# Graph layer: normalised nodes, edge ReLU network, mean by destination node

A Trainium2 kernel in raw Bass, and a series of changes to it. Each change is traced through the code, then its result is given.

The kernel builds two node tables, `p_table` and `q_table`, and forms ReLU(p[src] + q[dst]) for each edge, sums it by destination, multiplies by W2 and divides by the edge count. Edges are handled in quads of 512 and couples of two quads: the GPSIMD queue gathers `p` rows into a ring of 28 slots, the tensor engine spreads `q` rows into `z`, the vector engine adds the two, the scalar engine applies the ReLU, and the tensor engine sums by destination through `member` into `u_bank`. The first `Q0` quads are not gathered; one-hot matmuls count their edges per destination and source, and the counts weight the products of those few dense nodes. Five instruction streams run side by side, all but the GPSIMD one round by round, and only the written semaphore waits order one engine against another. A second path, `general`, stands beside `fast`.

## The inputs

The reference program's inputs, by name, type and shape:

~~~text
x: float32 [12500, 64]
src: int32 [200000]
dst: int32 [200000]
L0_gnn_W1: float32 [128, 128]
L0_gnn_b1: float32 [128]
L0_gnn_W2: float32 [128, 64]
L0_gnn_b2: float32 [64]
~~~

## The kernel

This version passes the check below. Parts that the changes do not touch are left out, as marked.

~~~python
import math
from contextlib import ExitStack
import concourse.bass as bass
from concourse import mybir
F32 = mybir.dt.float32
BF16 = mybir.dt.bfloat16
I32 = mybir.dt.int32
ALU = mybir.AluOpType
U16 = mybir.dt.uint16
ACT = mybir.ActivationFunctionType
AX = mybir.AxisListType
NODES, FEAT, HID, EDGES = 12500, 64, 128, 200000
EPS = 1e-5
NP = 125
NT = NODES // NP
PAIRS = NT // 2
SPLIT = 112
UNIT = 4
UNITS = -(-PAIRS // UNIT)
LOADS = (0, 1, 3, 6, 9, UNITS)
STAGES, HS = 4, 2
WIN = 128
QE = 512
QUADS = -(-EDGES // QE)
FULL = EDGES // QE
REST = EDGES - FULL * QE
CHUNKS = -(-EDGES // 128)
QT = -(-QUADS // 128)
RAW, RAW_A = 10, 6
SLOTS, RING = 36, 28
AHEAD_LEAST, AHEAD_STEP = 8, 48
WINDOWS = 8
COUNTS = 16
Q0 = 26
COUPLES = -(-(QUADS - Q0) // 2)
GROUP_SIZES = ((126, 4), (320, 2), (QT * 128, 1))
def groups():
    first, sizes = Q0, []
    for to, size in GROUP_SIZES:
        while first < min(to, QUADS):
            sizes.append(range(first, min(first + size, QUADS)))
            first += size
    return sizes
GROUPS = groups()
GROUP = [None] * Q0 + [i for i, quads in enumerate(GROUPS) for _ in quads]
def couple(m):
    return range(Q0 + 2 * m, min(Q0 + 2 * m + 2, QUADS))
def couple_of(n):
    return (n - Q0) // 2
BLOCKS = []
# ... lines 51 to 55 left out
BLOCK = [k for m in range(COUPLES) for k, groups_k in enumerate(BLOCKS) if GROUP[Q0 + 2 * m] in groups_k]
BLOCK_END = [couple_of(GROUPS[groups_k[-1]][-1]) for groups_k in BLOCKS]
PARTS = [sorted({GROUP[n] for n in couple(m)}) for m in range(COUPLES)]
def parts_to(m):
    return sum(len(p) for p in PARTS[:m])
def groups_to(k):
    return sum(len(p) for p in BLOCKS[:k])
FAR = 255.0
PAD = 65535
MOST = NODES // WIN + 2
ACOLS = 12800
BT = 4
BATCHES = NT // BT
LATE = 4
RISE = NODES / (EDGES / QE) ** 2
# ... lines 71 to 77 left out
MEAN_BLOCK = [min(BLOCK[couple_of(last_quad(b))] + 1, len(BLOCKS) - 1) for b in range(BATCHES)]
BEFORE, AFTER = 0.75, 1.75
def near(n):
    first = math.ceil(RISE * max(n - BEFORE, 0) ** 2 - 1 - 0.01)
    return range(max(first, 0), math.floor(RISE * (n + AFTER) ** 2 + 0.01) + 1)
DENSE = max(near(n)[-1] for n in range(Q0)) + 1
NC = 4 * Q0
HIGH_DIGITS = -(-NODES // 512)
PER_GROUP = 125 // HIGH_DIGITS
DGROUPS = -(-DENSE // PER_GROUP)
TALLIES = [(i, 4 * n + c) for i in range(DGROUPS) for n in range(Q0) for c in range(4)
           if near(n)[0] < PER_GROUP * (i + 1) and near(n)[-1] >= PER_GROUP * i]
TALLY_FIRST = [min(p for p, (i, _) in enumerate(TALLIES) if i == k) for k in range(DGROUPS)]
TALLY_LAST = [max(p for p, (i, _) in enumerate(TALLIES) if i == k) for k in range(DGROUPS)]
ROUND_TALLIES, TALLY_ROUND, TALLY_PLACES = 5, 3, 10
def tallies(m):
    first = ROUND_TALLIES * (m - TALLY_ROUND)
    return range(max(first, 0), max(min(first + ROUND_TALLIES, len(TALLIES)), 0))
def tally_round(p):
    return TALLY_ROUND + p // ROUND_TALLIES
SPAN = 1024
SPANS = -(-NODES // SPAN)
TAIL = NODES - SPAN * (SPANS - 1)
BUFFERS = 6
PRODUCT_ROUND = tally_round(len(TALLIES) - 1) + 7
SPAN_ROUNDS = [10] * (SPANS - 1) + [5]
SPAN_FIRST = [PRODUCT_ROUND + sum(SPAN_ROUNDS[:k]) for k in range(SPANS)]
PRODUCT_LAST = PRODUCT_ROUND + sum(SPAN_ROUNDS) - 1
SPREAD_FROM = PRODUCT_ROUND
MEMBER_FROM = PRODUCT_ROUND
def products_in(m):
    for k in range(SPANS):
        if 0 <= m - SPAN_FIRST[k] < SPAN_ROUNDS[k]:
            r, of = m - SPAN_FIRST[k], SPAN_ROUNDS[k]
            return [(k, d) for d in range(DENSE * r // of, DENSE * (r + 1) // of)]
    return []
def span_of(k):
    return SPAN if k < SPANS - 1 else TAIL
MEAN_AT_OF = [BLOCK_END[k] + 2 for k in MEAN_BLOCK]
# ... lines 117 to 120 left out
ORDER = sorted(range(BATCHES), key=lambda b: MEAN_AT_OF[b])
MEAN_AT = [MEAN_AT_OF[b] for b in ORDER]
assert len(set(MEAN_AT)) == BATCHES
STORED = (0, 4, 8, 12, 16, 20, 23, 24, BATCHES)
STORES = sorted((1 + max(ORDER.index(b) for b in range(first, to)), first, to) for first, to in zip(STORED, STORED[1:]))
def gnn_kernel(nc, x, src, dst, W1, b1, W2, b2, out):
    p_table = nc.dram_tensor("p_table", [NODES, HID], F32).ap()
    q_table = nc.dram_tensor("q_table", [NODES + WIN, HID], F32).ap()
    rel_table = nc.dram_tensor("rel_table", [QT * 128, QE], BF16).ap()
    tally_table = nc.dram_tensor("tally_table", [DGROUPS * PER_GROUP * HIGH_DIGITS, 512], U16).ap()
    ctx = ExitStack()
    with ctx:
        def sb(name, shape, dt=F32):
            return ctx.enter_context(nc.sbuf_tensor(name, shape, dt))
        def sem(name):
            return ctx.enter_context(nc.semaphore(name))
        def sems(names):
            return [sem(n) for n in names.split()]
# ... lines 139 to 161 left out
        NE = QT * QE
        ZERO_DVE, ZERO_ACT = (2 * NE, 2 * NE + 3800), (2 * NE + 3800, 2 * NE + 6600)
# ... lines 164 to 186 left out
        P_AT, UNIT_COLS = RAW * 512, 2 * UNIT * HID
        HT_AT = SLOTS * 512 - PAIRS * NP
        RAW_AT = HT_AT - 4 * RAW * FEAT
        HT_SLOT, RAW_SLOT = HT_AT // 512, RAW_AT // 512
        p_stage = [slots[0:NP, P_AT + k * UNIT_COLS:P_AT + (k + 1) * UNIT_COLS] for k in range(STAGES)]
        ht = slots[:, HT_AT:HT_AT + PAIRS * NP].rearrange("p (b n) -> p b n", n=NP)
        raw_h = slots[:, RAW_AT:RAW_AT + 4 * RAW * FEAT].rearrange("p (j f) -> p j f", f=FEAT)
        def above_ring(at, words, dt):
            at += RING * 512
            return slots[:, at:at + words].bitcast(dt)
        low_digits = slots[:, RING * 512:RING * 512 + 512]
        low_hot = [above_ring(512 + 256 * k, 256, BF16) for k in range(TALLY_PLACES)]
        high_hot = [above_ring(3072 + 64 * k, 64, BF16)[:, 0:125] for k in range(TALLY_PLACES)]
        tally_stage = above_ring(3712, 256, U16)[0:125, :]
        q_dense = above_ring(3712, 128, F32)[0:DENSE, :]
        tally_row = [above_ring(512 * k, 512, U16) for k in range(BUFFERS)]
        product = [above_ring(512 * k, 512, BF16) for k in range(BUFFERS)]
        p_rows = above_ring(3072, 1024, F32).rearrange("p (j h) -> p j h", h=HID)
        parts_d = norms[:, 0:SPANS * DENSE].rearrange("p (d k) -> p d k", k=SPANS)
        digit_i, digit, src_of_edge = (norms[:, NC * k:NC * (k + 1)] for k in range(3))
        high_key, low_key = (norms[:, SPANS * DENSE + NC * k:SPANS * DENSE + NC * (k + 1)] for k in range(2))
        added, by_count = (norms[:, SPANS * DENSE + DENSE * k:SPANS * DENSE + DENSE * (k + 1)] for k in range(2))
        minus_q = norms[:, 1020:1020 + DENSE]
        edges_d, of_node = norms[0:125, 1081:1081 + DGROUPS], norms[0:125, 1095:1095 + PER_GROUP]
        assert 3 * NC <= SPANS * DENSE and SPANS * DENSE + 2 * NC <= 1020 and DENSE <= min(61, NC) and DGROUPS <= 14
        work = sb("work", [128, STAGES * UNIT_COLS + 512])
        q_stage = [work[0:NP, k * UNIT_COLS:(k + 1) * UNIT_COLS] for k in range(STAGES)]
        raw_t = rows_b[:, :].bitcast(F32).rearrange("p (n k e) -> p n k e", n=2, k=4)
        spans_i = work[0:1, STAGES * UNIT_COLS:STAGES * UNIT_COLS + 512].bitcast(I32)
        w1_flat = w1[:, :, :, :].rearrange("p a b h -> p (a b h)")
        qw = [(work if k < 4 else w1_flat)[:, HID * (k % 4):HID * (k % 4 + 1)] for k in range(WINDOWS)]
# ... lines 218 to 220 left out
        z_all = [ctx.enter_context(nc.psum_tensor(f"z{i}", [128, 1024], F32)) for i in range(2)]
        single = [ctx.enter_context(nc.psum_tensor(f"bank{i}", [128, 512], F32))[:, :] for i in (2, 3, 6, 7)]
# ... lines 223 to 274 left out
        def pairs(tiles):
            return tiles.rearrange("p (b j) f -> p b (j f)", j=2)
        def columns_of(table, t):
            return table[:, 512 * t:512 * (t + 1)].rearrange("e (q c) -> e c q", c=4)
        def tile_of(b):
            return b[:, :].rearrange("e (c q) -> e c q", c=4)
        def edges_of(table, t):
            if t == 0:
                return table[:, t, :].rearrange("q (e c) -> q c e", c=4)
            return table[:, t, :].rearrange("q (c e) -> q c e", c=4)
        def chunks_of(n):
            return CHUNKS - 4 * n if n == QUADS - 1 else 4
        def unit_pairs(u):
            return min(UNIT, PAIRS - UNIT * u)
        def banks_of(u):
            return -(-unit_pairs(u) // 2)
        def banks_to(u):
            return sum(banks_of(k) for k in range(u))
        def all_out(k):
            return 32 * len(range(k, UNITS, STAGES))
        def slot(n):
            return (n - Q0) % RING
        def fars_to(m):
            return max(m - SPREAD_FROM, 0) + max(m - MEMBER_FROM, 0)
        def chunks_in(m):
            return sum(chunks_of(n) for n in couple(m))
        def rows_of_p(m):
            k = slot(Q0 + 2 * m)
            return g[:, k:k + 2, :].rearrange("p k c -> p (k c)")[:, 0:HID * chunks_in(m)]
        def rows_landed(m):
            rounds, k = divmod(m, RING // 2)
            return 128 * (rounds - (2 * k < RAW)) + 16 * chunks_in(m)
        def first_nodes(eng, n):
            _, nodes = nc.values_load_multi_w_load_instructions(
                base_i[0:1, n:min(n + 8, QUADS)], engines=[eng.engine], min_val=0, max_val=NODES - 1,
                skip_runtime_bounds_check_because="dst holds nodes")
            return nodes
# ... lines 312 to 318 left out
        def window_start(eng, low_n, j):
            return nc.s_assert_within(eng.snap(low_n + j * WIN), 0, NODES - 1, skip_runtime_bounds_check_because=
                                      "the quad's windows start at or below its largest dst")
        def first_rows_in(eng):
            eng.wait_ge(raw_p_done, RAW)
            for k in range(RAW // 2, RING // 2):
                eng.wait_ge(gathered[k], 128)
# ... lines 326 to 395 left out
            def store_tallies(i):
                sp.wait_ge(tally_staged, i + 1)
                at = i * PER_GROUP * HIGH_DIGITS
                sp.dma_start(tally_table[at:at + PER_GROUP * HIGH_DIGITS, :], tally_stage).then_inc(tally_out, 16)
# ... lines 400 to 419 left out
            def dense(m):
                if m == TALLY_ROUND - 3:
                    sp.dma_start(q_dense, q_table[0:DENSE, :]).then_inc(q_dense_in, 16)
                for i in range(DGROUPS):
                    if m == tally_round(TALLY_LAST[i]) + 6:
                        store_tallies(i)
                if m == PRODUCT_ROUND:
                    load_p_rows(0)
                for k, d in products_in(m - 2):
                    load_tallies(DENSE * k + d, k, d)
                for k in range(1, SPANS):
                    if m == SPAN_FIRST[k - 1] + 4:
                        load_p_rows(k)
            def fast():
                stores = 0
                sp.wait_ge(rel_out, 16)
                for m in range(COUPLES):
                    if m % 2 == 0:
                        load_rows(m // 2)
                    for n in couple(m):
                        if (n - Q0) % 8 == 0:
                            firsts = first_nodes(sp, n)
                        if n == GROUPS[GROUP[n]][0]:
                            load_window(GROUP[n], firsts[(n - Q0) % 8])
                    dense(m)
                    if m == MEAN_AT[STORES[stores][0] - 1] + 7:
                        store_means(stores)
                        stores += 1
                while stores < len(STORES):
                    store_means(stores)
                    stores += 1
# ... lines 451 to 462 left out
        def _(pool):
            nc.gpsimd.memset(ident[:, :], 0.0).then_inc(idents, 1)
            pool.wait_ge(idents, 1)
            nc.gpsimd.affine_select(out=ident[:, :], in_=ident[:, :], compare_op=ALU.not_equal, fill=1.0,
                                    base=0, pattern=[[-1, 128]], channel_multiplier=1).then_inc(idents, 1)
            nc.gpsimd.iota(columns[:, :], pattern=[[1, WIN]], base=0, channel_multiplier=0,
                           allow_small_or_imprecise_dtypes=True).then_inc(consts, 1)
            nc.gpsimd.iota(rows_f[:, :], pattern=[[0, 1]], base=0, channel_multiplier=1,
                           allow_small_or_imprecise_dtypes=True).then_inc(consts, 1)
            nc.gpsimd.iota(shift[:, :], pattern=[[WIN, MOST]], base=0, channel_multiplier=0,
                           allow_small_or_imprecise_dtypes=True).then_inc(consts, 1)
            pool.wait_ge(idx_in, 16)
            for n in range(RAW):
# ... lines 476 to 481 left out
            def gather(n):
                r = n - Q0
                if r == RAW or n % 128 == 0:
                    pool.wait_ge(src_table, n // 128 + 1)
                if r == RAW_SLOT:
                    pool.wait_ge(raw_psum, RAW // 2)
                if r == HT_SLOT:
                    pool.wait_ge(q_psum, UNITS)
                if r >= RING and r % 4 == 0:
                    ahead = max(AHEAD_LEAST, RING - 4 * ((r - RING) // AHEAD_STEP))
                    pool.wait_ge(u_psum, (r - ahead) // 2 + 2)
                for j in range(chunks_of(n)):
                    nc.gpsimd.indirect_dma_start(
                        out=g[:, slot(n), j * HID:(j + 1) * HID], out_offset=None, in_=p_table,
                        in_offset=bass.IndirectOffsetOnAxis(ap=src_e[:, 4 * n + j:4 * n + j + 1], axis=0))\
                        .then_inc(gathered[slot(n) // 2], 16)
            def fast():
                for n in range(Q0 + RING, QUADS):
                    gather(n)
# ... lines 501 to 514 left out
        def _(act):
            nc.scalar.preload_act_table(ACT.Sqrt)
            act.wait_ge(w1_zero, 1)
            for half in (0, 1):
                act.dma_start(w1[FEAT * half:FEAT * (half + 1), half, :, :],
                              W1.rearrange("(a f) h -> f a h", a=2)).then_inc(w_in, 16)
            act.dma_start(b1_all[:, :], b1.rearrange("(o h) -> o h", o=1).to_broadcast([NP, HID])).then_inc(b1_in, 16)
            act.dma_start(w2[:, :], W2).then_inc(w2_in, 16)
            act.wait_ge(fold_done, 1)
            act.dma_start(fold[FEAT:FEAT + 1, 0:FEAT], b2.rearrange("(o f) -> o f", o=1)).then_inc(b2_in, 16)
            act.wait_ge(zeroed, 1)
            def no_sums(at, to):
                nc.scalar.copy(sums[:, at:to], zeros[0:FEAT + 1, 0:1].to_broadcast([FEAT + 1, to - at]))\
                    .then_inc(v_zero, 1)
            no_sums(*ZERO_ACT)
            act.wait_ge(eps_there, 1)
            def root_of(n, rows, to):
                act.wait_ge(m2_done, n + 1)
                nc.scalar.activation(to, to, ACT.Sqrt, bias=eps[0:rows, :], scale=1.0 / FEAT).then_inc(std_done, 1)
            def load_root(n):
                s = slice(2 * UNIT * LOADS[n], min(2 * UNIT * LOADS[n + 1], NT))
                root_of(n, NP, var[:, s])
# ... lines 537 to 548 left out
            def src_of(t, b):
                act.wait_ge(src_psum, t + 1)
                nc.scalar.copy(columns_of(src_e, t), tile_of(b)).then_inc(src_table, 1)
# ... lines 552 to 561 left out
            def raw_t_of(r):
                act.wait_ge(raw_psum, r + 1)
                if r >= 2:
                    act.wait_ge(raw_p_psum, 2 * (r - 1))
                nc.scalar.activation(raw_t[:, r % 2, :, :], h_bank[r % 2][:, :].rearrange("p (k e) -> p k e", k=4),
                                     ACT.Relu).then_inc(raw_turned, 1)
            def raw_p_of(n):
                act.wait_ge(raw_p_psum, n + 1)
                nc.scalar.copy(g[:, n, :], bank[6 + n % 2][:, :]).then_inc(raw_p_done, 1)
            root_of(len(LOADS) - 1, 128, r_var[:, 0:4 * RAW_A])
            for r in range(RAW // 2):
# ... lines 573 to 578 left out
                src_of(t, bank[6 + t % 2])
            no_sums(ZERO_ACT[1], ACOLS)
            act.wait_ge(dst_psum, QT)
            act.wait_ge(row_table, QT)
            no_sums(0, 2 * NE)
            def spread_of(m):
                act.wait_ge(rows_there[m // 2 % 2], 16 * (m // 4 + 1))
                at, w = 2 * QE * (m % 2), 128 * chunks_in(m)
                nc.scalar.activation(spreads[m % 2][:, 0:w], rows_of[m // 2 % 2][:, at:at + w], ACT.Abs,
                                     bias=rows_f[:, :], scale=-1.0).then_inc(far_done, 1)
                act.wait_ge(far_done, fars_to(m) + 1)
                at = 0
                for k, i in enumerate(PARTS[m]):
                    w = 128 * sum(chunks_of(n) for n in couple(m) if GROUP[n] == i)
                    j = (parts_to(m) + k) % COUNTS
                    to = spreads[m % 2][:, at:at + w]
                    nc.scalar.activation(to, to, ACT.Relu, bias=1.0, scale=-1.0, accum_out=count[:, j:j + 1])\
                        .then_inc(spread_done, 1)
                    at += w
            def members_of(m):
                act.wait_ge(u_psum, m - 1)
                for c in range(8):
                    last = nc.scalar.activation(member[:, m % 2, c, :], columns[:, :], ACT.Abs,
                                                bias=rel_e[:, NC + 8 * m + c:NC + 8 * m + c + 1], scale=-1.0)
                last.then_inc(far_done, 1)
                act.wait_ge(far_done, fars_to(m + 1))
                to = member[:, m % 2, :, :]
                nc.scalar.activation(to, to, ACT.Relu, bias=1.0, scale=-1.0)
            def relu(m):
                act.wait_ge(z_done, m + 1)
                nc.scalar.activation(rows_of_p(m), rows_of_p(m), ACT.Relu).then_inc(r_done, 1)
            def copy_sums(k):
                w = WIN * len(BLOCKS[k])
                act.wait_ge(u_psum, BLOCK_END[k] + 1)
                nc.scalar.copy(sums_u[:, k % 2, 0:w], u_bank[k % 2][:, 0:w]).then_inc(u_copied, 1)
            def far_low_of(p):
                if p >= TALLY_PLACES:
                    act.wait_ge(tallied, p - TALLY_PLACES + 1)
                j = TALLIES[p][1]
                nc.scalar.activation(low_hot[p % TALLY_PLACES], low_digits, ACT.Abs, bias=low_key[:, j:j + 1], scale=1.0)\
                    .then_inc(far_low_done, 1)
            def low_hot_of(p):
                act.wait_ge(far_low_done, p + 1)
                nc.scalar.activation(low_hot[p % TALLY_PLACES], low_hot[p % TALLY_PLACES], ACT.Relu, bias=1.0, scale=-1.0)\
                    .then_inc(low_hot_done, 1)
            def stage_tallies(i):
                act.wait_ge(tally_psum, i + 1)
                if i:
                    act.wait_ge(tally_out, 16 * i)
                nc.scalar.activation(tally_stage, tally_bank[i % 2][0:125, :], ACT.Copy,
                                     accum_out=edges_d[:, i:i + 1]).then_inc(tally_staged, 1)
            def dense(m):
                if m == TALLY_ROUND:
                    act.wait_ge(edge_keys, 10)
                    act.wait_ge(q_dense_psum, 1)
                for i in range(DGROUPS):
                    if m == tally_round(TALLY_LAST[i]) + 2:
                        stage_tallies(i)
                of = tallies(m)
                for p in of[0:1]:
                    far_low_of(p)
                for p in of:
                    if p + 1 in of:
                        far_low_of(p + 1)
                    low_hot_of(p)
            def fast():
                act.wait_ge(dst_table, QT)
                for m in range(COUPLES + 1):
                    if SPREAD_FROM <= m + 1 < COUPLES:
                        spread_of(m + 1)
                    if m < COUPLES:
                        relu(m)
                    if m >= 1 and m - 1 == BLOCK_END[BLOCK[m - 1]]:
                        copy_sums(BLOCK[m - 1])
                    if MEMBER_FROM <= m + 1 < COUPLES:
                        members_of(m + 1)
                    dense(m)
            def general():
                first_rows_in(act)
                def window_general(n, j, m):
                    act.wait_ge(m_turned, m)
                    nc.scalar.copy(spreads[0][:, 0:QE], turn_bank[:, :]).then_inc(m_spread, 1)
                    act.wait_ge(z_made, m)
                    nc.scalar.activation(g[:, 2, :], g[:, 1, :], ACT.Relu).then_inc(r_made, 1)
                    act.wait_ge(u_made, m)
                    nc.scalar.copy(sums_u[:, 0, 0:WIN], u_bank[0][:, 0:WIN]).then_inc(u_moved, 1)
# ... lines 665 to 667 left out
        def _(dve):
# ... lines 669 to 692 left out
            def load_tiles(n):
                return slice(2 * UNIT * LOADS[n], min(2 * UNIT * LOADS[n + 1], NT))
# ... lines 695 to 701 left out
            def load_scales(n):
                s = load_tiles(n)
                scales_of(n, two[:, s], var[:, s], rstd[:, s], shift_n[:, s])
# ... lines 705 to 803 left out
            dve.wait_ge(dense_range, 2)
            nc.vector.scalar_tensor_tensor(below, low[0:Q0, 0:1], 1.0, edge, ALU.add, ALU.is_lt).then_inc(dense_range, 1)
            dve.wait_ge(dense_range, 3)
            nc.vector.tensor_scalar(edge, rows_f[0:Q0, :], AFTER, 0.0, ALU.add, ALU.max).then_inc(dense_range, 1)
            dve.wait_ge(dense_range, 4)
            nc.vector.scalar_tensor_tensor(edge, edge, RISE, edge, ALU.mult, ALU.mult).then_inc(dense_range, 1)
            dve.wait_ge(dense_range, 5)
            nc.vector.tensor_tensor(above, edge, high[0:Q0, 0:1], ALU.is_lt).then_inc(dense_range, 1)
            dve.wait_ge(dense_range, 6)
            nc.vector.tensor_tensor(below, below, above, ALU.add).then_inc(dense_range, 1)
            dve.wait_ge(dense_range, 7)
            nc.vector.scalar_tensor_tensor(worst[0:Q0, 0:1], below, float(WIN), worst[0:Q0, 0:1],
                                           ALU.mult, ALU.add).then_inc(worst_done, 1)
            for t in range(QT):
                nc.vector.tensor_scalar(rel_q[:, t, :].rearrange("q (c e) -> q c e", c=4), edges_of(dst_f, t),
                                        low_group[:, t:t + 1], FAR, ALU.subtract, ALU.min).then_inc(row_table, 1)
            dve.wait_ge(span_psum, 2)
            nc.vector.tensor_copy(worst_i[:, :], bank[2][0:1, :]).then_inc(worst_done_i, 1)
# ... lines 822 to 825 left out
            for t in range(QT):
                dve.wait_ge(dst_psum, t + 1)
                w = base[:, 128 * t:128 * (t + 1)].rearrange("e (o q) -> e o q", o=1)
                nc.vector.tensor_tensor(columns_of(rel_e, t), tile_of(bank[t % 2]), w.to_broadcast([128, 4, 128]),
                                        ALU.subtract).then_inc(dst_table, 1)
            dve.wait_ge(src_table, QT)
            nc.vector.tensor_copy(columns_p, columns[:, :]).then_inc(columns_done, 1)
            for k in range(STAGES):
                dve.wait_ge(q_out[k], all_out(k))
            def spread_of(m):
                dve.wait_ge(rows_there[m // 2 % 2], 16 * (m // 4 + 1))
                at = 0
                for k, i in enumerate(PARTS[m]):
                    w = 128 * sum(chunks_of(n) for n in couple(m) if GROUP[n] == i)
                    row = 2 * QE * (m % 2) + at
                    j = (parts_to(m) + k) % COUNTS
                    nc.vector.tensor_scalar(spreads[m % 2][:, at:at + w], rows_of[m // 2 % 2][:, row:row + w], rows_f[:, :],
                                            0.0, ALU.is_equal, ALU.add, accum_out=count[:, j:j + 1]).then_inc(spread_done, 1)
                    at += w
            def members_of(m):
                if m >= 2:
                    dve.wait_ge(u_psum, m - 1)
                nc.vector.tensor_tensor(member[:, m % 2, :, :],
                                        columns_p.unsqueeze(1).to_broadcast([128, 8, WIN]),
                                        rel_e[:, NC + 8 * m:NC + 8 * m + 8].unsqueeze(2).to_broadcast([128, 8, WIN]),
                                        ALU.is_equal)
            def add_rows(m):
                dve.wait_ge(zq_done, m + 1)
                if 2 * m < RAW:
                    dve.wait_ge(raw_p_done, 2 * m + 2)
                else:
                    dve.wait_ge(gathered[slot(Q0 + 2 * m) // 2], rows_landed(m))
                nc.vector.tensor_tensor(rows_of_p(m), z[:, 0:HID * chunks_in(m)], rows_of_p(m), ALU.add)\
                    .then_inc(z_done, 1)
            def add_sums(k, firsts):
                dve.wait_ge(v_psum, k + 1)
                for j, i in enumerate(BLOCKS[k]):
                    if j:
                        dve.wait_ge(v_done, groups_to(k) + j)
                    v = sums[:, bass.ds(firsts[(GROUPS[i][0] - Q0) % 8], WIN)]
                    nc.vector.tensor_tensor(v, v, v_bank[:, WIN * j:WIN * (j + 1)], ALU.add).then_inc(v_done, 1)
            def means(i):
                b, k = ORDER[i], i % 2
                dve.wait_ge(o_psum, i + 1)
                if i >= 2:
                    dve.wait_ge(mean_done, i - 1)
                nc.vector.tensor_scalar(most[:, k, :], o[:, :, FEAT], 1.0, None, ALU.max).then_inc(most_done, 1)
                dve.wait_ge(most_done, i + 1)
                nc.vector.reciprocal(inverse[:, k, :], most[:, k, :]).then_inc(inverse_done, 1)
# ... lines 875 to 880 left out
            def edge_keys_of():
                nc.vector.tensor_scalar(digit_i.bitcast(I32), src_e[:, 0:NC], 9, None, ALU.arith_shift_right)\
                    .then_inc(edge_keys, 1)
                dve.wait_ge(edge_keys, 1)
                nc.vector.tensor_copy(digit, digit_i.bitcast(I32)).then_inc(edge_keys, 1)
                nc.vector.tensor_copy(src_of_edge, src_e[:, 0:NC]).then_inc(edge_keys, 1)
                dve.wait_ge(edge_keys, 3)
                nc.vector.scalar_tensor_tensor(high_key, rel_e[:, 0:NC], float(HIGH_DIGITS), digit, ALU.mult, ALU.add)\
                    .then_inc(edge_keys, 1)
                nc.vector.scalar_tensor_tensor(low_key, digit, 512.0, src_of_edge, ALU.mult, ALU.subtract)\
                    .then_inc(edge_keys, 1)
                for k in range(4):
                    nc.vector.tensor_scalar(low_digits[:, 128 * k:128 * (k + 1)], columns[:, :], float(128 * k), None, ALU.add)\
                        .then_inc(edge_keys, 1)
                nc.vector.tensor_reduce(of_node, ident[0:125, 0:125].rearrange("p (j a) -> p j a", a=HIGH_DIGITS), AX.X, ALU.add)\
                    .then_inc(edge_keys, 1)
            def high_hot_of(p):
                if p == 0:
                    dve.wait_ge(edge_keys, 5)
                if p >= TALLY_PLACES:
                    dve.wait_ge(tallied, p - TALLY_PLACES + 1)
                i, j = TALLIES[p]
                nc.vector.tensor_scalar(high_hot[p % TALLY_PLACES], columns_p[:, 0:125], high_key[:, j:j + 1],
                                        float(-PER_GROUP * HIGH_DIGITS * i), ALU.subtract, ALU.is_equal).then_inc(high_hot_done, 1)
            def product_of(i, k, d):
                dve.wait_ge(tally_in[i % BUFFERS], 16 * (i // BUFFERS + 1))
                dve.wait_ge(turned_done, k + 1)
                w = span_of(k)
                nc.vector.scalar_tensor_tensor(product[i % BUFFERS][:, 0:w], turned[:, 0:w], minus_q[:, d:d + 1],
                                               tally_row[i % BUFFERS][:, 0:w], ALU.max, ALU.mult,
                                               accum_out=parts_d[:, d, k:k + 1]).then_inc(product_done, 1)
            def dense(m):
                if m == TALLY_ROUND - 2:
                    edge_keys_of()
                if m == TALLY_ROUND:
                    dve.wait_ge(q_dense_psum, 1)
                    nc.vector.tensor_scalar(minus_q, tally_bank[1][:, 0:DENSE], -1.0, None, ALU.mult).then_inc(minus_q_done, 1)
                    dve.wait_ge(minus_q_done, 1)
                for k, d in products_in(m):
                    product_of(DENSE * k + d, k, d)
                if m == PRODUCT_LAST + 1:
                    dve.wait_ge(product_done, SPANS * DENSE)
                    nc.vector.tensor_reduce(added, parts_d, AX.X, ALU.add).then_inc(added_done, 1)
                    dve.wait_ge(edges_psum, 1)
                    nc.vector.tensor_tensor(by_count, minus_q, tally_bank[0][:, 0:DENSE], ALU.mult).then_inc(added_done, 1)
                    dve.wait_ge(added_done, 2)
                    nc.vector.tensor_tensor(by_count, added, by_count, ALU.subtract).then_inc(added_done, 1)
                if m == PRODUCT_LAST + 2:
                    dve.wait_ge(v_dense_psum, 1)
                    dve.wait_ge(v_done, groups_to(BLOCK[m - 2]))
                    nc.vector.tensor_tensor(sums[:, 0:DENSE], sums[:, 0:DENSE], tally_bank[1][0:FEAT + 1, 0:DENSE], ALU.add)\
                        .then_inc(dense_added, 1)
            def fast():
                spread_of(0)
                dve.wait_ge(dst_table, QT)
                dve.wait_ge(columns_done, 1)
                dve.wait_ge(windows, 1)
                dve.wait_ge(v_zero, 4)
                for m in range(COUPLES + 4):
                    if m + 1 < min(SPREAD_FROM, COUPLES):
                        spread_of(m + 1)
                    if m < COUPLES:
                        if m < MEMBER_FROM:
                            if m - 1 in MEAN_AT:
                                dve.wait_ge(o_psum, MEAN_AT.index(m - 1) + 1)
                            members_of(m)
                        for p in tallies(m):
                            high_hot_of(p)
                        add_rows(m)
                        dense(m)
                    if 2 <= m < COUPLES + 2:
                        if (m - 2) % 4 == 0:
                            firsts = first_nodes(dve, Q0 + 2 * (m - 2))
                        k = BLOCK[m - 2]
                        if m - 2 == BLOCK_END[k]:
                            add_sums(k, firsts)
                    for i in range(BATCHES):
                        if MEAN_AT[i] + 1 == m:
                            means(i)
            def general():
# ... lines 961 to 971 left out
                def window_general(n, j, m):
# ... lines 973 to 977 left out
                    for k in range(4):
                        last = nc.vector.tensor_scalar(member[:, 0, k, :], columns[:, :], shift[:, bass.ds(j, 1)],
                                                       rel_e[:, bass.ds(n * 4 + k, 1)], ALU.add, ALU.is_equal)
                    last.then_inc(m_made, 1)
                    dve.wait_ge(m_spread, m)
                    nc.vector.tensor_reduce(count[:, 0:1], spreads[0][:, 0:QE], AX.X, ALU.add).then_inc(counted, 1)
# ... lines 984 to 988 left out
                def quad_done(n):
                    dve.sem_inc(rows_used, 1)
# ... lines 991 to 996 left out
        def _(pe):
# ... lines 998 to 1070 left out
            pe.wait_ge(low_done, 1)
            pe.wait_ge(raw_turned, RAW // 2)
            for t in range(QT):
                last = nc.tensor.matmul(bank[0][:, 128 * t:128 * (t + 1)], low[:, t:t + 1].to_broadcast([128, 128]),
# ... lines 1075 to 1084 left out
            pe.wait_ge(dst_cast, 1)
            pe.wait_ge(base_done, 1 + len(GROUP_SIZES))
            turn_edges(dst_f, 0, bank[0], dst_psum)
            pe.wait_ge(span_done_i, 1)
# ... lines 1089 to 1094 left out
            pe.wait_ge(dst_table, QT)
            pe.wait_ge(src_table, QT)
            pe.wait_ge(worst_done_i, 1)
            def spread_q(m):
                pe.wait_ge(spread_done, parts_to(m + 1))
                if m:
                    pe.wait_ge(z_done, m)
                for n in couple(m):
                    i = GROUP[n]
                    if n == GROUPS[i][0]:
                        pe.wait_ge(window_in[i % WINDOWS], 16 * (i // WINDOWS + 1))
                    for c in range(chunks_of(n)):
                        at = 512 * (n % 2) + 128 * c
                        last = nc.tensor.matmul(z[:, at:at + HID], spreads[m % 2][:, at:at + 128],
                                                qw[i % WINDOWS], start=True, stop=True)
                last.then_inc(zq_done, 1)
            def sum_edges(m):
                pe.wait_ge(r_done, m + 1)
                k = BLOCK[m]
                for n in couple(m):
                    i = GROUP[n]
                    at = WIN * BLOCKS[k].index(i)
                    for c in range(chunks_of(n)):
                        last = nc.tensor.matmul(u_bank[k % 2][:, at:at + WIN], g[:, slot(n), HID * c:HID * (c + 1)],
                                                member[:, m % 2, 4 * (n % 2) + c, :], start=n == GROUPS[i][0] and c == 0,
                                                stop=n == GROUPS[i][-1] and c == chunks_of(n) - 1)
                last.then_inc(u_psum, 1)
            def turn_counts(parts, at):
                for j in parts:
                    nc.tensor.matmul(v_bank[FEAT:FEAT + 1, at:at + WIN], count[:, j % COUNTS:j % COUNTS + 1], ident[:, :],
                                     start=j == parts[0], stop=j == parts[-1])
            def times_w2(k):
                if k:
                    pe.wait_ge(v_done, groups_to(k))
                for j, i in enumerate(BLOCKS[k]):
                    parts = [parts_to(m) + p for m in range(COUPLES) for p, of in enumerate(PARTS[m]) if of == i]
                    turn_counts(parts, WIN * j)
                w = WIN * len(BLOCKS[k])
                pe.wait_ge(u_copied, k + 1)
                nc.tensor.matmul(v_bank[0:FEAT, 0:w], w2[:, :], sums_u[:, k % 2, 0:w],
                                 start=True, stop=True).then_inc(v_psum, 1)
            def turn_sums(i):
                b = ORDER[i]
# ... lines 1138 to 1142 left out
                    last = nc.tensor.matmul(o[:, j, :], sums[:, first:first + 2 * NP - 1:2], fold[:, :],
                                            start=True, stop=True)
                last.then_inc(o_psum, 1)
            def tally(p):
                i, j = TALLIES[p]
                pe.wait_ge(high_hot_done, p + 1)
                pe.wait_ge(low_hot_done, p + 1)
                if p == TALLY_FIRST[i]:
                    if i >= 2:
                        pe.wait_ge(tally_staged, i - 1)
                    else:
                        pe.wait_ge(minus_q_done, 1)
                last = nc.tensor.matmul(tally_bank[i % 2][0:125, :], high_hot[p % TALLY_PLACES], low_hot[p % TALLY_PLACES],
                                        start=p == TALLY_FIRST[i], stop=p == TALLY_LAST[i])
                last.then_inc(tallied, 1)
                if p == TALLY_LAST[i]:
                    pe.wait_ge(tallied, p + 1)
                    pe.sem_inc(tally_psum, 1)
            def turn_p(k):
                pe.wait_ge(p_rows_in, 16 * (k + 1) if k < SPANS - 1 else 16 * (k + 2))
                if k:
                    pe.wait_ge(product_done, DENSE * k)
                else:
                    pe.wait_ge(tally_staged, DGROUPS)
                for j in range(-(-span_of(k) // 128)):
                    rows = min(128, span_of(k) - 128 * j)
                    last = nc.tensor.transpose(turned[:, 128 * j:128 * j + rows], p_rows[0:rows, j, :], ident[0:rows, 0:rows])
                last.then_inc(turned_done, 1)
            def dense(m):
                if m == TALLY_ROUND - 1:
                    pe.wait_ge(q_dense_in, 16)
                    nc.tensor.transpose(tally_bank[1][:, 0:DENSE], q_dense, ident[0:DENSE, 0:DENSE]).then_inc(q_dense_psum, 1)
                for p in tallies(m - 1):
                    tally(p)
                for k in range(SPANS):
                    if m == SPAN_FIRST[k] - 1:
                        turn_p(k)
                if m == PRODUCT_LAST:
                    pe.wait_ge(product_done, SPANS * DENSE)
                    pe.wait_ge(edge_keys, 10)
                    for i in range(DGROUPS):
                        at, to = PER_GROUP * i, min(PER_GROUP * (i + 1), DENSE)
                        last = nc.tensor.matmul(tally_bank[0][:, at:to], edges_d[:, i:i + 1].to_broadcast([125, 128]),
                                                of_node[:, 0:to - at], start=True, stop=True)
                    last.then_inc(edges_psum, 1)
                if m == PRODUCT_LAST + 1:
                    pe.wait_ge(added_done, 3)
                    for i in range(DGROUPS):
                        at, to = PER_GROUP * i, min(PER_GROUP * (i + 1), DENSE)
                        nc.tensor.matmul(tally_bank[1][FEAT:FEAT + 1, at:to], edges_d[:, i:i + 1], of_node[:, 0:to - at],
                                         start=True, stop=True)
                    nc.tensor.matmul(tally_bank[1][0:FEAT, 0:DENSE], w2[:, :], by_count, start=True, stop=True)\
                        .then_inc(v_dense_psum, 1)
            def fast():
                spread_q(0)
                for m in range(COUPLES + 3):
                    if 2 <= m < COUPLES + 2 and m - 2 == BLOCK_END[BLOCK[m - 2]]:
                        times_w2(BLOCK[m - 2])
                    if 1 <= m <= COUPLES:
                        sum_edges(m - 1)
                    if m + 1 < COUPLES:
                        spread_q(m + 1)
                    dense(m)
                    for i in range(BATCHES):
                        if MEAN_AT[i] == m:
                            pe.wait_ge(v_done, groups_to(MEAN_BLOCK[ORDER[i]] + 1))
                            if ORDER[i] == 0:
                                pe.wait_ge(dense_added, 1)
                            turn_sums(i)
            def general():
                def window_general(n, j, m):
                    loads = pe.to_reg(m * 16)
                    pe.wait_ge(m_made, m)
                    for c in range(4):
                        last = nc.tensor.transpose(turn_bank[:, 128 * c:128 * (c + 1)], member[:, 0, c, :], ident[:, :])
# ... lines 1218 to 1232 left out
                    nc.tensor.matmul(v_bank[0:FEAT, 0:WIN], w2[:, :], sums_u[:, 0, 0:WIN],
                                     start=True, stop=True).then_inc(v_made, 1)
                items(pe, None, window_general)
                pe.wait_ge(all_added, 1)
# ... lines 1237 to 1239 left out
_INS = ["x", "src", "dst", "L0_gnn_W1", "L0_gnn_b1", "L0_gnn_W2", "L0_gnn_b2"]
def kernel(**inputs):
# ... lines 1242 to 1247 left out
    for name in _INS:
        a = _np.ascontiguousarray(inputs[name])
        arrays[f"in_{name}_dram"] = a
        args.append(nc.dram_tensor(f"in_{name}_dram", a.shape, _mybir.dt.from_np(a.dtype), kind="ExternalInput").ap())
    out = nc.dram_tensor("out_0_dram", [NODES, FEAT], F32, kind="ExternalOutput").ap()
# ... lines 1253 to 1256 left out
~~~

## The check

Each version is built for the chip and then run in the instruction-level simulator with its race detector on. The run must end, and the outputs must be finite and agree with the reference within bounds. A version can fail by a data race (a PSUM bank conflict among them), a semaphore race, a deadlock, NaN or inf, wrong values, a read of memory that it has not written, or a refusal by the build. The simulator fills memory that was never written with NaN and refuses most reads of bytes that still belong to an earlier tile.

## Change 1, to the kernel above

~~~diff
--- before.py
+++ after.py
@@ -27,7 +27,7 @@
 CHUNKS = -(-EDGES // 128)
 QT = -(-QUADS // 128)
 RAW, RAW_A = 10, 6
-SLOTS, RING = 36, 28
+SLOTS, RING = 36, 26
 AHEAD_LEAST, AHEAD_STEP = 8, 48
 WINDOWS = 8
 COUNTS = 16
@@ -487,7 +487,7 @@
                     pool.wait_ge(raw_psum, RAW // 2)
                 if r == HT_SLOT:
                     pool.wait_ge(q_psum, UNITS)
-                if r >= RING and r % 4 == 0:
+                if r >= RING and (r - RING) % 4 == 0:
                     ahead = max(AHEAD_LEAST, RING - 4 * ((r - RING) // AHEAD_STEP))
                     pool.wait_ge(u_psum, (r - ahead) // 2 + 2)
                 for j in range(chunks_of(n)):
~~~

The edit shortens the gather ring from 28 slots to 26 and counts the phase of the `u_psum` wait in `gather` from `RING`. Two things are to be checked: whether each `u_psum` wait covers all four quads whose slots the following gathers overwrite, and whether the `above_ring` buffers, now 1024 words lower, are written only after the last reads of `ht` beneath them.

`gather` now waits at `r` = 26, 30, 34 and so on. The next four gathers write the slots that quads `r - 26` to `r - 23`, counted from `Q0`, held: couple `(r - 26) // 2` and its successor. With `ahead` = 26 the wait asks `u_psum` for `(r - 26) // 2 + 2`, just those couples, and `sum_edges` increments it on a couple's last reading matmul. A smaller `ahead`, down to 8, raises the count to at most `r // 2 - 2`, below the `r // 2` couples already gathered, so each wait covers its slots and can be met.

The `above_ring` buffers and `low_digits` now all start at word 13312 or above and end by 17408, inside `ht` at 12182 to 18432. `gather` treats `q_psum` at `UNITS` as the release of `ht`. The vector engine waits for every `q_out[k]` before `fast`, and the scalar engine's `low_hot` follows `edge_keys` at 10. SP loads `p_rows` and `tally_row` only after its `tally_staged` waits. `q_dense` moves from pairs 46 and 47 to pairs 38 and 39, an earlier unit, behind SP's waits for every `q_out[k]`.

Verdict: it passes the check.

Result: the version passed the check.

## Change 2, on top of change 1

~~~diff
--- before.py
+++ after.py
@@ -582,6 +582,8 @@
             act.wait_ge(row_table, QT)
             no_sums(0, 2 * NE)
             def spread_of(m):
+                if m == SPREAD_FROM:
+                    act.wait_ge(spread_done, parts_to(m))
                 act.wait_ge(rows_there[m // 2 % 2], 16 * (m // 4 + 1))
                 at, w = 2 * QE * (m % 2), 128 * chunks_in(m)
                 nc.scalar.activation(spreads[m % 2][:, 0:w], rows_of[m // 2 % 2][:, at:at + w], ACT.Abs,
@@ -606,7 +608,7 @@
                 nc.scalar.activation(to, to, ACT.Relu, bias=1.0, scale=-1.0)
             def relu(m):
                 act.wait_ge(z_done, m + 1)
-                nc.scalar.activation(rows_of_p(m), rows_of_p(m), ACT.Relu).then_inc(r_done, 1)
+                nc.scalar.activation(rows_of_p(m), z[:, 0:HID * chunks_in(m)], ACT.Relu).then_inc(r_done, 1)
             def copy_sums(k):
                 w = WIN * len(BLOCKS[k])
                 act.wait_ge(u_psum, BLOCK_END[k] + 1)
@@ -833,6 +835,8 @@
             for k in range(STAGES):
                 dve.wait_ge(q_out[k], all_out(k))
             def spread_of(m):
+                if m >= 2:
+                    dve.wait_ge(zq_done, m - 1)
                 dve.wait_ge(rows_there[m // 2 % 2], 16 * (m // 4 + 1))
                 at = 0
                 for k, i in enumerate(PARTS[m]):
@@ -848,15 +852,7 @@
                 nc.vector.tensor_tensor(member[:, m % 2, :, :],
                                         columns_p.unsqueeze(1).to_broadcast([128, 8, WIN]),
                                         rel_e[:, NC + 8 * m:NC + 8 * m + 8].unsqueeze(2).to_broadcast([128, 8, WIN]),
-                                        ALU.is_equal)
-            def add_rows(m):
-                dve.wait_ge(zq_done, m + 1)
-                if 2 * m < RAW:
-                    dve.wait_ge(raw_p_done, 2 * m + 2)
-                else:
-                    dve.wait_ge(gathered[slot(Q0 + 2 * m) // 2], rows_landed(m))
-                nc.vector.tensor_tensor(rows_of_p(m), z[:, 0:HID * chunks_in(m)], rows_of_p(m), ALU.add)\
-                    .then_inc(z_done, 1)
+                                        ALU.is_equal).then_inc(m_made, 1)
             def add_sums(k, firsts):
                 dve.wait_ge(v_psum, k + 1)
                 for j, i in enumerate(BLOCKS[k]):
@@ -946,7 +942,6 @@
                             members_of(m)
                         for p in tallies(m):
                             high_hot_of(p)
-                        add_rows(m)
                         dense(m)
                     if 2 <= m < COUPLES + 2:
                         if (m - 2) % 4 == 0:
@@ -1098,7 +1093,7 @@
             def spread_q(m):
                 pe.wait_ge(spread_done, parts_to(m + 1))
                 if m:
-                    pe.wait_ge(z_done, m)
+                    pe.wait_ge(r_done, m)
                 for n in couple(m):
                     i = GROUP[n]
                     if n == GROUPS[i][0]:
@@ -1106,10 +1101,22 @@
                     for c in range(chunks_of(n)):
                         at = 512 * (n % 2) + 128 * c
                         last = nc.tensor.matmul(z[:, at:at + HID], spreads[m % 2][:, at:at + 128],
-                                                qw[i % WINDOWS], start=True, stop=True)
+                                                qw[i % WINDOWS], start=c == 0, stop=False)
                 last.then_inc(zq_done, 1)
+            def add_rows(m):
+                if 2 * m < RAW:
+                    pe.wait_ge(raw_p_done, 2 * m + 2)
+                else:
+                    pe.wait_ge(gathered[slot(Q0 + 2 * m) // 2], rows_landed(m))
+                for n in couple(m):
+                    w = HID * chunks_of(n)
+                    last = nc.tensor.matmul(z[:, 512 * (n % 2):512 * (n % 2) + w], ident[:, :], g[:, slot(n), 0:w],
+                                            start=False, stop=True)
+                last.then_inc(z_done, 1)
             def sum_edges(m):
                 pe.wait_ge(r_done, m + 1)
+                if m < MEMBER_FROM:
+                    pe.wait_ge(m_made, m + 1)
                 k = BLOCK[m]
                 for n in couple(m):
                     i = GROUP[n]
@@ -1196,13 +1203,15 @@
             def fast():
                 spread_q(0)
                 for m in range(COUPLES + 3):
+                    if m < COUPLES:
+                        add_rows(m)
                     if 2 <= m < COUPLES + 2 and m - 2 == BLOCK_END[BLOCK[m - 2]]:
                         times_w2(BLOCK[m - 2])
-                    if 1 <= m <= COUPLES:
-                        sum_edges(m - 1)
+                    dense(m)
                     if m + 1 < COUPLES:
                         spread_q(m + 1)
-                    dense(m)
+                    if m < COUPLES:
+                        sum_edges(m)
                     for i in range(BATCHES):
                         if MEAN_AT[i] == m:
                             pe.wait_ge(v_done, groups_to(MEAN_BLOCK[ORDER[i]] + 1))
~~~

The edit moves `add_rows` from the vector engine to identity matmuls accumulating in `z`, has `relu` read `z`, and reorders the tensor engine's rounds. Two things are to be checked: whether each chunk in a bank of `z` starts fresh under `start=c == 0` before the rows are added, and whether the waits on `m_made`, `zq_done` and `spread_done` order all uses of `member` and `spreads`.

`spread_q` puts quad `n` at `512 * (n % 2) + 128 * c`, so a couple's two quads fill separate 512-column banks. `start=c == 0` clears the written-bits of the whole bank. By the Trainium skill's PSUM page a later matmul without the flag overwrites where the bit is clear, so chunks 1 to 3 start fresh, and the identity matmul of `add_rows` adds where the bits are now set. `relu(m)` waits for `z_done` at `m + 1`, and `spread_q(m + 1)` for `r_done` at `m + 1`.

There are 212 tallies, so `MEMBER_FROM` and `SPREAD_FROM` are 45 + 7 = 52. Below 52, `members_of(m)` waits for `u_psum` at `m - 1` and `sum_edges(m)` for `m_made` at `m + 1`; from 52 the scalar engine fills `member` ahead of `relu(m)`, whose `r_done` gates `sum_edges`. The vector `spread_of(m)` waits for `zq_done` at `m - 1`, covering `spread_q(m - 2)`; the scalar one follows `relu(m - 2)`, hence `add_rows(m - 2)`. `parts_to(52)` is 52, so the scalar engine's first `spread_done` increment follows the vector engine's last.

Verdict: it passes the check.

Result: the version passed the check.

## Change 3, on top of change 2

~~~diff
--- before.py
+++ after.py
@@ -31,9 +31,9 @@
 AHEAD_LEAST, AHEAD_STEP = 8, 48
 WINDOWS = 8
 COUNTS = 16
-Q0 = 26
+Q0 = 28
 COUPLES = -(-(QUADS - Q0) // 2)
-GROUP_SIZES = ((126, 4), (320, 2), (QT * 128, 1))
+GROUP_SIZES = ((128, 4), (320, 2), (QT * 128, 1))
 def groups():
     first, sizes = Q0, []
     for to, size in GROUP_SIZES:
@@ -89,7 +89,8 @@
            if near(n)[0] < PER_GROUP * (i + 1) and near(n)[-1] >= PER_GROUP * i]
 TALLY_FIRST = [min(p for p, (i, _) in enumerate(TALLIES) if i == k) for k in range(DGROUPS)]
 TALLY_LAST = [max(p for p, (i, _) in enumerate(TALLIES) if i == k) for k in range(DGROUPS)]
-ROUND_TALLIES, TALLY_ROUND, TALLY_PLACES = 5, 3, 10
+ROUND_TALLIES, TALLY_ROUND, TALLY_PLACES = 6, 3, 12
+VECTOR_TALLIES = (1, 4)
 def tallies(m):
     first = ROUND_TALLIES * (m - TALLY_ROUND)
     return range(max(first, 0), max(min(first + ROUND_TALLIES, len(TALLIES)), 0))
@@ -100,11 +101,15 @@
 TAIL = NODES - SPAN * (SPANS - 1)
 BUFFERS = 6
 PRODUCT_ROUND = tally_round(len(TALLIES) - 1) + 7
-SPAN_ROUNDS = [10] * (SPANS - 1) + [5]
+SPAN_ROUNDS = [10] * (SPANS - 1) + [6]
 SPAN_FIRST = [PRODUCT_ROUND + sum(SPAN_ROUNDS[:k]) for k in range(SPANS)]
 PRODUCT_LAST = PRODUCT_ROUND + sum(SPAN_ROUNDS) - 1
 SPREAD_FROM = PRODUCT_ROUND
 MEMBER_FROM = PRODUCT_ROUND
+def on_vector(p):
+    return p % ROUND_TALLIES in VECTOR_TALLIES
+def on_scalar_to(p):
+    return sum(not on_vector(k) for k in range(p))
 def products_in(m):
     for k in range(SPANS):
         if 0 <= m - SPAN_FIRST[k] < SPAN_ROUNDS[k]:
@@ -196,19 +201,19 @@
             return slots[:, at:at + words].bitcast(dt)
         low_digits = slots[:, RING * 512:RING * 512 + 512]
         low_hot = [above_ring(512 + 256 * k, 256, BF16) for k in range(TALLY_PLACES)]
-        high_hot = [above_ring(3072 + 64 * k, 64, BF16)[:, 0:125] for k in range(TALLY_PLACES)]
-        tally_stage = above_ring(3712, 256, U16)[0:125, :]
-        q_dense = above_ring(3712, 128, F32)[0:DENSE, :]
+        high_hot = [above_ring(3584 + 64 * k, 64, BF16)[:, 0:125] for k in range(TALLY_PLACES)]
+        tally_stage = above_ring(4352, 256, U16)[0:125, :]
+        q_dense = above_ring(4352, 128, F32)[0:DENSE, :]
         tally_row = [above_ring(512 * k, 512, U16) for k in range(BUFFERS)]
         product = [above_ring(512 * k, 512, BF16) for k in range(BUFFERS)]
         p_rows = above_ring(3072, 1024, F32).rearrange("p (j h) -> p j h", h=HID)
         parts_d = norms[:, 0:SPANS * DENSE].rearrange("p (d k) -> p d k", k=SPANS)
         digit_i, digit, src_of_edge = (norms[:, NC * k:NC * (k + 1)] for k in range(3))
-        high_key, low_key = (norms[:, SPANS * DENSE + NC * k:SPANS * DENSE + NC * (k + 1)] for k in range(2))
-        added, by_count = (norms[:, SPANS * DENSE + DENSE * k:SPANS * DENSE + DENSE * (k + 1)] for k in range(2))
-        minus_q = norms[:, 1020:1020 + DENSE]
-        edges_d, of_node = norms[0:125, 1081:1081 + DGROUPS], norms[0:125, 1095:1095 + PER_GROUP]
-        assert 3 * NC <= SPANS * DENSE and SPANS * DENSE + 2 * NC <= 1020 and DENSE <= min(61, NC) and DGROUPS <= 14
+        high_key, low_key = (norms[:, NC * k:NC * (k + 1)] for k in (3, 4))
+        minus_q, added = (norms[:, SPANS * DENSE + DENSE * k:SPANS * DENSE + DENSE * (k + 1)] for k in range(2))
+        by_count, low_seen = minus_q, norms[:, 1086:1086 + TALLY_PLACES]
+        edges_d, of_node = norms[0:125, 1060:1060 + DGROUPS], norms[0:125, 1080:1080 + PER_GROUP]
+        assert 5 * NC <= SPANS * DENSE and (SPANS + 2) * DENSE <= 1060 and DENSE <= NC and DGROUPS <= 20 and TALLY_PLACES <= 14
         work = sb("work", [128, STAGES * UNIT_COLS + 512])
         q_stage = [work[0:NP, k * UNIT_COLS:(k + 1) * UNIT_COLS] for k in range(STAGES)]
         raw_t = rows_b[:, :].bitcast(F32).rearrange("p (n k e) -> p n k e", n=2, k=4)
@@ -617,10 +622,10 @@
                 if p >= TALLY_PLACES:
                     act.wait_ge(tallied, p - TALLY_PLACES + 1)
                 j = TALLIES[p][1]
-                nc.scalar.activation(low_hot[p % TALLY_PLACES], low_digits, ACT.Abs, bias=low_key[:, j:j + 1], scale=1.0)\
+                nc.scalar.activation(low_hot[p % TALLY_PLACES], low_digits, ACT.Abs, bias=low_key[:, j:j + 1], scale=-1.0)\
                     .then_inc(far_low_done, 1)
             def low_hot_of(p):
-                act.wait_ge(far_low_done, p + 1)
+                act.wait_ge(far_low_done, on_scalar_to(p + 1))
                 nc.scalar.activation(low_hot[p % TALLY_PLACES], low_hot[p % TALLY_PLACES], ACT.Relu, bias=1.0, scale=-1.0)\
                     .then_inc(low_hot_done, 1)
             def stage_tallies(i):
@@ -636,12 +641,12 @@
                 for i in range(DGROUPS):
                     if m == tally_round(TALLY_LAST[i]) + 2:
                         stage_tallies(i)
-                of = tallies(m)
+                of = [p for p in tallies(m) if not on_vector(p)]
                 for p in of[0:1]:
                     far_low_of(p)
-                for p in of:
-                    if p + 1 in of:
-                        far_low_of(p + 1)
+                for p, after in zip(of, of[1:] + [None]):
+                    if after:
+                        far_low_of(after)
                     low_hot_of(p)
             def fast():
                 act.wait_ge(dst_table, QT)
@@ -883,7 +888,7 @@
                 dve.wait_ge(edge_keys, 3)
                 nc.vector.scalar_tensor_tensor(high_key, rel_e[:, 0:NC], float(HIGH_DIGITS), digit, ALU.mult, ALU.add)\
                     .then_inc(edge_keys, 1)
-                nc.vector.scalar_tensor_tensor(low_key, digit, 512.0, src_of_edge, ALU.mult, ALU.subtract)\
+                nc.vector.scalar_tensor_tensor(low_key, digit, -512.0, src_of_edge, ALU.mult, ALU.add)\
                     .then_inc(edge_keys, 1)
                 for k in range(4):
                     nc.vector.tensor_scalar(low_digits[:, 128 * k:128 * (k + 1)], columns[:, :], float(128 * k), None, ALU.add)\
@@ -892,7 +897,7 @@
                     .then_inc(edge_keys, 1)
             def high_hot_of(p):
                 if p == 0:
-                    dve.wait_ge(edge_keys, 5)
+                    dve.wait_ge(edge_keys, 10)
                 if p >= TALLY_PLACES:
                     dve.wait_ge(tallied, p - TALLY_PLACES + 1)
                 i, j = TALLIES[p]
~~~

The edit raises `Q0` to 28, runs six tallies a round over twelve places, makes the scalar engine skip those in `VECTOR_TALLIES`, and repacks `norms` and the `above_ring` buffers. Two things are to be checked: whether `low_hot_done` reaches the count that `tally` awaits for every `p`, and whether `low_hot[p % TALLY_PLACES]` holds tally `p`'s own one-hot rows when the matmul reads it.

The scalar engine's `of` now drops every `p` with `p % 6` in `(1, 4)`, and only `low_hot_of` increments `low_hot_done`. `tally(p)` still waits for `p + 1`. `Q0` = 28 gives 236 tallies, of which 157 stay on the scalar engine, so the wait for 236 could never be met and the tensor engine would park. That is a second fault. The early waits are met out of step: `tally(1)` asks for 2, and tallies 0 and 2 supply it.

`tally(1)` then multiplies `high_hot[1]` by `low_hot[1]`. Only `far_low_of` and `low_hot_of` write `low_hot`, neither is called for `p` = 1, and `high_hot_of(1)` writes `high_hot` alone. `low_hot[1]` is words 14080 to 14335 of `slots`, inside `ht` at 12182 to 18432, so old fp32 words are read there as bf16 pairs. Of a word's low half, one pattern in 256 has an all-ones exponent, and 32768 such halves are read. The matmul takes in NaN at the second tally, before the counts run short.

Verdict: it produces NaN or inf.

Result: the version produced NaN or inf.

~~~text
NonfiniteError: g has 65 nan elements, 0.09918212890625%
~~~

## Change 4, on top of change 2

~~~diff
--- before.py
+++ after.py
@@ -835,8 +835,6 @@
             for k in range(STAGES):
                 dve.wait_ge(q_out[k], all_out(k))
             def spread_of(m):
-                if m >= 2:
-                    dve.wait_ge(zq_done, m - 1)
                 dve.wait_ge(rows_there[m // 2 % 2], 16 * (m // 4 + 1))
                 at = 0
                 for k, i in enumerate(PARTS[m]):
@@ -852,7 +850,15 @@
                 nc.vector.tensor_tensor(member[:, m % 2, :, :],
                                         columns_p.unsqueeze(1).to_broadcast([128, 8, WIN]),
                                         rel_e[:, NC + 8 * m:NC + 8 * m + 8].unsqueeze(2).to_broadcast([128, 8, WIN]),
-                                        ALU.is_equal).then_inc(m_made, 1)
+                                        ALU.is_equal)
+            def add_rows(m):
+                dve.wait_ge(zq_done, m + 1)
+                if 2 * m < RAW:
+                    dve.wait_ge(raw_p_done, 2 * m + 2)
+                else:
+                    dve.wait_ge(gathered[slot(Q0 + 2 * m) // 2], rows_landed(m))
+                nc.vector.tensor_tensor(rows_of_p(m), z[:, 0:HID * chunks_in(m)], rows_of_p(m), ALU.add)\
+                    .then_inc(z_done, 1)
             def add_sums(k, firsts):
                 dve.wait_ge(v_psum, k + 1)
                 for j, i in enumerate(BLOCKS[k]):
~~~

The edit defines `add_rows` again among the vector engine's functions, drops the `m_made` increment from `members_of`, and drops the `zq_done` wait from the vector engine's `spread_of`. Two things are to be checked: whether `spreads[m % 2]` is rewritten only after `spread_q(m - 2)` has read it, and whether `m_made` reaches the `m + 1` that `sum_edges` awaits while `m < MEMBER_FROM`.

`spread_of(2)` on the vector engine rewrites `spreads[0]`, which the eight matmuls of `spread_q(0)` read. Ahead of it that queue holds `spread_of(0)`, the waits on `dst_table`, `columns_done`, `windows` and `v_zero`, then `spread_of(1)` and `members_of(0)`. None of these waits for `zq_done` or `u_psum`. The restored vector `add_rows` contains `dve.wait_ge(zq_done, m + 1)`, but `fast` on that engine never calls it. The wait on `rows_there[1]` says that the rows have arrived, but nothing of the reads of `spread_q(0)`. Meanwhile `spread_q(0)` may still be reading `spreads[0]`, so the write to `spreads[0]` is unordered against its reads: a data race in round 1.

`m_made` is a second fault. `members_of` no longer increments it and nothing else in `fast` does, so `sum_edges(0)` would wait for 1 forever and `u_psum` would stay at 0. The vector engine first waits on `u_psum` in `members_of(2)`, round 2. It reaches `spread_of(2)` in round 1, so the race is met first.

Verdict: it fails with a data race.

Result: the version failed with a data race.

~~~text
RaceCondition: Single-core race (core 0)
WRITE(work) without proper synchronization with prior op READ(work) which is PE instruction #235, but this WRITE is only synchronized with PE instructions through #234.
Prior Instruction I-23734 :  PE Matmult wait:S[window_in0]>=16 out=[dt.float32@z0_set:[[1024, 128], [1, 128]]] in=[dt.float32@work_set:[[4608, 128], [1, 128]], dt.float32@work_set+2560:[[4608, 128], [1, 128]]] start_tensor_calc=True stop_tensor_calc=False tile_size=(128, 128) tile_position=(0, 0) 
[cut]
~~~
